# A change to a kernel

A Trainium2 kernel in Tile for eight cores. Each change is traced through the code before it is run; then its result is given, and at the end why.

## The inputs

From the reference program:

~~~python
kernel_name = 'mk_adj_preln_d4_adj_r2_e48ccd'
~~~

The reference program's inputs, by name, type and shape, before any split over the cores:

~~~text
x: bfloat16 [4096, 128]
adj: bfloat16 [4096, 4096]
L0_gnn_W_in: bfloat16 [128, 128]
L0_gnn_W_out: bfloat16 [128, 128]
L2_gnn_weight: bfloat16 [256, 128]
L3_gnn_W: bfloat16 [128, 128]
L3_gnn_b: bfloat16 [128]
~~~

## The kernel

This version passes the check below.

~~~python
from concourse import mybir
from concourse.masks import make_identity
BF = mybir.dt.bfloat16
F32 = mybir.dt.float32
ALU = mybir.AluOpType
ACT = mybir.ActivationFunctionType
CORES = ("core_a", "core_b", "hbm")
G = [list(range(8))]
EPS = 1e-5
def input_shard_spec():
    return {"x": (CORES, None), "adj": (CORES, None)}
def kernel(tc, ins, outs):
    nc = tc.nc
    x, adj, out = ins["x"], ins["adj"], outs[0]
    from contextlib import ExitStack
    with ExitStack() as ctx:
        sb = ctx.enter_context(tc.sbuf_pool(name="sb", bufs=1))
        wk = ctx.enter_context(tc.sbuf_pool(name="wk", bufs=3))
        ps = ctx.enter_context(tc.psum_pool(name="ps", bufs=1))
        A0 = [sb.tile([128, 512], BF, name=f"A0_{b}") for b in range(4)]
        A = [None] + [sb.tile([128, 4, 512], BF, name=f"A{s}") for s in range(1, 8)]
        AT = [sb.tile([128, 2, 512], BF, name=f"AT{j}") for j in range(14)]
        S7 = sb.tile([128, 16, 128], BF, name="S7")
        AT7 = sb.tile([128, 2, 512, 2], BF, name="BT")
        xs = sb.tile([128, 4, 128], BF, name="xs")
        wio = sb.tile([128, 256], BF, name="wio")
        wa = sb.tile([128, 128], BF, name="wa")
        wb = sb.tile([128, 128], BF, name="wb")
        w3 = sb.tile([128, 128], BF, name="w3")
        b3 = sb.tile([128, 2, 128], BF, name="b3")
        bb = sb.tile([128, 128], BF, name="bb")
        ones = sb.tile([128, 128], BF, name="ones")
        ftp = [sb.tile([128, 2, 128], BF, name=f"ftp{h}") for h in range(5)]
        ident = sb.tile([128, 128], BF, name="ident")
        ctx.enter_context(tc.manual_schedule(engines={mybir.EngineType.PE, mybir.EngineType.DVE, mybir.EngineType.Activation, mybir.EngineType.SP, mybir.EngineType.Pool}))
        nc.scalar.dma_start(out=wio[:, 0:128], in_=ins["L0_gnn_W_in"][:, :])
        nc.scalar.dma_start(out=wio[:, 128:256], in_=ins["L0_gnn_W_out"][:, :])
        nc.scalar.preload_act_table(ACT.Sqrt)
        make_identity(nc, ident[:])
        nc.sync.dma_start(out=xs[:], in_=x.rearrange("(p b) f -> p b f", b=4))
        av = adj.rearrange("(p b) j -> p b j", b=4)
        for b in range(4):
            nc.sync.dma_start(out=A0[b][:], in_=av[:, b, 0:512])
        for s in range(1, 8):
            nc.sync.dma_start(out=A[s][:], in_=av[:, :, s * 512:(s + 1) * 512])
        nc.sync.dma_start(out=S7[:], in_=adj.rearrange("(a g) (s k r) -> s k a g r", g=16, s=8, k=4)[7])
        nc.gpsimd.memset(b3[:], 0.0)
        nc.gpsimd.memset(ones[:], 1.0)
        for h in range(5):
            nc.gpsimd.memset(ftp[h][:], 0.0)
        warm = sb.tile([128, 512], BF, name="warm")
        nc.vector.memset(warm[:], 0.0)
        def bank(tag, bufs, shape=(128, 512), dt=F32):
            return ps.tile(list(shape), dt, name=tag, tag=tag, bufs=bufs)
        def keep_warm(n, cols=512):
            dump = bank("misc", 2)
            for _ in range(n):
                nc.tensor.matmul(dump[:, 0:cols], warm[:, 0:128], warm[:, 0:cols], start=True, stop=True)
        keep_warm(5)
        gall = sb.tile([128, 8, 516], BF, name="gall")
        rs0 = [sb.tile([128, 8, 258], BF, name=f"rs0_{h}") for h in range(2)]
        rs1 = [sb.tile([128, 8, 128], BF, name=f"rs1_{c}") for c in range(4)]
        h2a = [sb.tile([128, 8, 128], BF, name=f"h2a_{c}") for c in range(4)]
        h3a = [sb.tile([128, 8, 128], BF, name=f"h3a_{c}") for c in range(4)]
        x1a = [sb.tile([128, 8, 128], BF, name=f"x1a_{c}") for c in range(4)]
        fin = [sb.tile([128, 8, 256], BF, name=f"fin_{c}") for c in range(5)]
        bufs = [gall, *rs0, *rs1, *h2a, *h3a, *x1a, *fin]
        nsem = len(bufs)
        gi = sb.tile([128, 4, 129], BF, name="gi")
        go = sb.tile([128, 4, 129], BF, name="go")
        snd0 = [sb.tile([128, 8, 2, 129], BF, name=f"snd0_{h}") for h in range(2)]
        snd1 = [sb.tile([128, 8, 128], BF, name=f"snd1_{c}") for c in range(4)]
        h1 = [sb.tile([128, 128], BF, name=f"h1_{b}") for b in range(4)]
        h2 = [sb.tile([128, 128], BF, name=f"h2_{c}") for c in range(4)]
        h2T = [sb.tile([128, 128], BF, name=f"h2T_{c}") for c in range(4)]
        h3 = [sb.tile([128, 128], BF, name=f"h3_{c}") for c in range(4)]
        x1s = [sb.tile([128, 128], BF, name=f"x1s_{c}") for c in range(4)]
        xo = [sb.tile([128, 2, 128], BF, name=f"xo_{c}") for c in range(5)]
        xp = [sb.tile([128, 128], F32, name=f"xp_{b}") for b in range(4)]
        x1 = [sb.tile([128, 128], F32, name=f"x1_{b}") for b in range(4)]
        x2 = [sb.tile([128, 128], F32, name=f"x2_{b}") for b in range(4)]
        x3p = [sb.tile([128, 2, 128], F32, name=f"x3_{h}") for h in range(2)]
        x3 = [x3p[b // 2][:, b % 2, :] for b in range(4)]
        eps = sb.tile([128, 1], F32, name="eps")
        nc.vector.memset(eps[:], EPS)
        def layernorm_relu(dst, src):
            st = wk.tile([128, 6], F32, name="st", bufs=4)
            mv = wk.tile([128, 2], F32, name="mv", bufs=4)
            rstd = wk.tile([128, 1], F32, name="rstd", bufs=4)
            r = wk.tile([128, 128], F32, name="r", bufs=4)
            def variance():
                nc.vector.bn_aggr(mv[:], st[:])
                nc.scalar.activation(rstd[:], mv[:, 1:2], ACT.Sqrt, bias=eps[:])
            return [lambda: nc.vector.bn_stats(st[:], src),
                    variance,
                    lambda: nc.vector.tensor_scalar(r[:], src, mv[:, 0:1], 0.0, ALU.subtract, ALU.max),
                    lambda: nc.vector.reciprocal(rstd[:], rstd[:]),
                    lambda: nc.vector.tensor_scalar(dst, r[:], rstd[:], None, ALU.mult)]
        def weave(first, second=(), lag=0):
            first, second = list(first), list(second)
            for i in range(max(len(first), lag + len(second))):
                if i < len(first):
                    first[i]()
                if 0 <= i - lag < len(second):
                    second[i - lag]()
        h0 = sb.tile([128, 4, 128], BF, name="h0")
        h0T = sb.tile([128, 4, 128], BF, name="h0T")
        nc.vector.memset(gi[:, :, 128:129], 1.0)
        nc.vector.memset(go[:, :, 128:129], 1.0)
        st0 = wk.tile([128, 4, 6], F32, name="st0", bufs=1)
        mv0 = wk.tile([128, 4, 2], F32, name="mv0", bufs=1)
        rs = wk.tile([128, 4], F32, name="rs", bufs=1)
        nm = wk.tile([128, 2], F32, name="nm", bufs=1)
        r0 = wk.tile([128, 2, 128], F32, name="r0", bufs=1)
        for b in range(4):
            nc.vector.bn_stats(st0[:, b, :], xs[:, b, :])
        for b in range(4):
            nc.vector.bn_aggr(mv0[:, b, :], st0[:, b, :])
        nc.scalar.activation(rs[:], mv0[:, :, 1:2].rearrange("p b o -> p (b o)"), ACT.Sqrt, bias=eps[:])
        for b in range(2):
            nc.vector.tensor_scalar(r0[:, b, :], xs[:, b, :], mv0[:, b, 0:1], 0.0, ALU.subtract, ALU.max)
        nc.vector.reciprocal(rs[:], rs[:])
        nc.vector.scalar_tensor_tensor(nm[:], mv0[:, 2:4, 0:1].rearrange("p b o -> p (b o)"), -1.0, rs[:, 2:4], ALU.mult, ALU.mult)
        for b in range(2):
            nc.vector.tensor_scalar(h0[:, b, :], r0[:, b, :], rs[:, b:b + 1], None, ALU.mult)
        for b in range(2, 4):
            nc.scalar.activation(h0[:, b, :], xs[:, b, :], ACT.Relu, bias=nm[:, b - 2:b - 1], scale=rs[:, b:b + 1])
        def tile_of(s, bq, b):
            return A[s][:, b, bq:512:4] if s else A0[b][:, bq:512:4]
        def project(h):
            pt = bank("misc", 2, (128, 256), BF)
            for k in range(2):
                nc.tensor.transpose(pt[:, k * 128:(k + 1) * 128], h0[:, 2 * h + k, :], ident[:])
            nc.vector.tensor_copy(h0T[:, 2 * h:2 * h + 2, :], pt[:].rearrange("p (b f) -> p b f", b=2))
        def project2(h):
            pg = bank("med", 2)
            for k in range(2):
                nc.tensor.matmul(pg[:, k * 256:(k + 1) * 256], h0T[:, 2 * h + k, :], wio[:], start=True, stop=True)
            v = pg[:].rearrange("p (k w f) -> p k w f", k=2, w=2)
            nc.vector.tensor_copy(go[:, 2 * h:2 * h + 2, 0:128], v[:, :, 1, :])
            nc.scalar.copy(gi[:, 2 * h:2 * h + 2, 0:128], v[:, :, 0, :])
        with tc.collective(replica_groups=G, shared_outs=[t[:] for t in bufs], sems=nsem) as cc:
            sem = dict(zip([id(t) for t in bufs], cc.sems))
            def bcast(dst, src, part=slice(0, 128), **how):
                inc = cc.remote_dma_broadcast_einops(dst[part, :, :], src, remote_sem=sem[id(dst)], **how)
                cc.wait_inc(sem[id(dst)], inc, acquire=[dst[:]])
            AG = dict(repeat="R p f -> S p R f")
            A2A = dict(rearrange="R p S f -> S p R f")
            def partials(s, hb):
                pc = bank("med" if hb == 0 else "misc", 2, (128, 2, 129))
                for bb in range(2):
                    for b in range(4):
                        nc.tensor.matmul(pc[:, bb, :], tile_of(s, 2 * hb + bb, b), go[:, b, :], start=b == 0, stop=b == 3)
                if s == 7 and hb == 1:
                    nc.scalar.copy(snd0[hb][:, s, :, :], pc[:])
                else:
                    nc.vector.tensor_copy(snd0[hb][:, s, :, :], pc[:])
            def transposes(s, hb, eng):
                tp = bank("big", 4, (128, 2, 512), BF)
                for bb in range(2):
                    for b in range(4):
                        nc.tensor.transpose(tp[:, bb, b * 128:(b + 1) * 128], tile_of(s, 2 * hb + bb, b), ident[:])
                if eng == "v":
                    nc.vector.tensor_copy(AT[2 * s + hb][:], tp[:])
                else:
                    nc.scalar.copy(AT[2 * s + hb][:], tp[:])
            tp0 = [bank("big", 4, (128, 2, 512), BF) for _ in range(2)]
            for b in range(4):
                for bq in range(4):
                    nc.tensor.transpose(tp0[bq // 2][:, bq % 2, b * 128:(b + 1) * 128], tile_of(0, bq, b), ident[:])
            project(0)
            project(1)
            project2(0)
            project2(1)
            for hb in range(2):
                nc.scalar.copy(AT[hb][:], tp0[hb][:])
            transposes(1, 0, "s")
            transposes(1, 1, "s")
            bcast(gall, gi[:].rearrange("p b f -> p (b f)"), **AG)
            for s in range(8):
                if s > 3:
                    transposes(2 + (s - 4) // 2, s % 2, "s")
                for hb in range(2):
                    partials(s, hb)
            for hb in range(2):
                bcast(rs0[hb], snd0[hb][:].rearrange("p s b f -> p s (b f)"), **A2A)
            def at(j):
                return AT[j // 2][:, j % 2, :] if j < 28 else AT7[:, j // 2 - 14, :, j % 2]
            def transposes7(h):
                i = S7[:].rearrange("p g r -> p (g r)").bitcast(F32).rearrange("p (g c h) -> p h g c", g=16, h=2)[:, h]
                o = AT7[:, h].rearrange("p n w -> p (n w)").bitcast(F32).rearrange("p (b a k) -> p k b a", b=4, k=4)
                nc.vector.transpose(o, i)
            rsum = sb.tile([128, 4, 129], F32, name="rsum")
            d0 = sb.tile([128, 4], F32, name="d0")
            inv0 = sb.tile([128, 4], F32, name="inv0")
            inv1 = sb.tile([128, 4], F32, name="inv1")
            z = sb.tile([128, 4], F32, name="z")
            def l0_sum(h):
                t4 = wk.tile([128, 4, 258], BF, name="t4", bufs=2)
                t2 = wk.tile([128, 2, 258], BF, name="t2", bufs=2)
                return [lambda: nc.vector.tensor_add(t4[:], rs0[h][:, 0:4, :], rs0[h][:, 4:8, :]),
                        lambda: nc.vector.tensor_add(t2[:], t4[:, 0:2, :], t4[:, 2:4, :]),
                        lambda: nc.vector.tensor_add(rsum[:, 2 * h:2 * h + 2, :].rearrange("p b f -> p (b f)"), t2[:, 0, :], t2[:, 1, :])]
            def l1_degrees():
                degc = rsum[:, :, 128:129].rearrange("p b o -> p (b o)")
                nc.gpsimd.tensor_scalar(z[:], degc, 0.0, None, ALU.is_equal)
                nc.gpsimd.tensor_add(inv1[:], degc, z[:])
                nc.vector.reciprocal(inv1[:], inv1[:])
                nc.gpsimd.tensor_scalar(z[:], z[:], -1.0, 1.0, ALU.mult, ALU.add)
                nc.gpsimd.tensor_mul(inv1[:], inv1[:], z[:])
            for i in range(6):
                transposes(4 + i // 2, i % 2, "s" if i % 2 else "v")
                if i in (2, 4):
                    transposes7(i // 2 - 1)
            nc.scalar.dma_start(out=wa[:], in_=ins["L2_gnn_weight"][0:128, :])
            nc.scalar.dma_start(out=wb[:], in_=ins["L2_gnn_weight"][128:256, :])
            nc.scalar.dma_start(out=w3[:], in_=ins["L3_gnn_W"][:, :])
            nc.scalar.dma_start(out=b3[0:1, :, :], in_=ins["L3_gnn_b"][None, None, :].to_broadcast([1, 2, 128]))
            nc.scalar.dma_start(out=bb[:], in_=ins["L3_gnn_b"][None, :].to_broadcast([128, 128]))
            def l0_degrees(h):
                degc = rsum[:, 2 * h:2 * h + 2, 128:129].rearrange("p b o -> p (b o)")
                return [lambda: nc.vector.scalar_tensor_tensor(d0[:, 2 * h:2 * h + 2], degc, 0.0, degc, ALU.is_le, ALU.max),
                        lambda: nc.vector.reciprocal(inv0[:, 2 * h:2 * h + 2], d0[:, 2 * h:2 * h + 2])]
            def l0_x(b):
                nc.gpsimd.tensor_scalar(xp[b][:], rsum[:, b, 0:128], inv0[:, b:b + 1], None, ALU.mult)
                nc.gpsimd.tensor_add(xp[b][:], xp[b][:], xs[:, b, :])
            acc = []
            rd = [wk.tile([128, 1], F32, name="rd", bufs=4) for _ in range(4)]
            rd1 = [wk.tile([128, 1], F32, name="rd1", bufs=4) for _ in range(4)]
            for b in range(4):
                acc.append(bank("big", 4, (128, 129)) if b < 2 else bank("med", 2, (128, 129)))
                for j in range(32):
                    nc.tensor.matmul(acc[b][:], at(j)[:, b * 128:(b + 1) * 128], gall[:, j // 4, (j % 4) * 129:(j % 4 + 1) * 129],
                                     start=j == 0, stop=j == 31)
            def row_degree(b):
                deg = acc[b][:, 128:129]
                return [lambda: nc.vector.tensor_scalar(rd1[b][:], deg, 0.0, None, ALU.is_le),
                        lambda: nc.vector.scalar_tensor_tensor(rd[b][:], deg, 1.0, rd1[b][:], ALU.mult, ALU.max),
                        lambda: nc.vector.reciprocal(rd[b][:], rd[b][:])]
            def l0_chain(b):
                return [lambda: nc.vector.scalar_tensor_tensor(x1[b][:], acc[b][:, 0:128], rd[b][:], xp[b][:], ALU.mult, ALU.add),
                        *layernorm_relu(h1[b][:], x1[b][:])]
            x0 = [lambda: nc.vector.scalar_tensor_tensor(xp[0][:], rsum[:, 0, 0:128], inv0[:, 0:1], xs[:, 0, :], ALU.mult, ALU.add)]
            steps = {**{f"p{h}": l0_sum(h) for h in range(2)}, **{f"g{h}": l0_degrees(h) for h in range(2)}, "x0": x0,
                     **{f"r{b}": row_degree(b) for b in range(4)}, **{f"c{b}": l0_chain(b) for b in range(4)},
                     "x1": [lambda: l0_x(1)], "x2": [lambda: l0_x(2), lambda: l0_x(3)]}
            for k in ("p0 p0 p0 p1 g0 r0 g0 x1 r0 p1 r0 x0 p1 c0 g1 r1 c0 g1 x2 x2 r1 c0 r1 c0 c1 c0 c1 c0 c1 r2 c1 r2 c1 r2 c1 "
                      "c2 c2 c2 r3 c2 r3 c2 r3 c2 c3 c3 c3 c3 c3 c3").split():
                steps[k].pop(0)()
            l1_degrees()
            def l1_mm(pbs, c, b):
                for s in range(8):
                    nc.tensor.matmul(pbs[s // 4][:, s % 4 * 128:(s % 4 + 1) * 128], tile_of(s, c, b), h1[b][:],
                                     start=b == 0 and s % 4 == 0, stop=b == 3, skip_group_check=True)
            def l1_send(pbs, c):
                for hs in range(2):
                    dst = snd1[c][:, hs * 4:hs * 4 + 4, :]
                    src = pbs[hs][:].rearrange("p (s f) -> p s f", s=4)
                    if hs == 0 and c != 2:
                        nc.vector.tensor_copy(dst, src)
                    else:
                        nc.scalar.copy(dst, src)
                bcast(rs1[c], snd1[c][:], **A2A)
            def l1_sum(c):
                sm = bank("misc", 2, (128, 128))
                for r in range(8):
                    nc.tensor.matmul(sm[:], ident[:], rs1[c][:, r, :], start=r == 0, stop=r == 7)
                return [lambda: nc.vector.scalar_tensor_tensor(x2[c][:], sm[:], inv1[:, c:c + 1], x1[c][:], ALU.mult, ALU.add),
                        *layernorm_relu(h2[c][:], x2[c][:]),
                        lambda: bcast(h2a[c], h2[c][:], **AG)]
            def l1_sum_vector(c):
                u4 = wk.tile([128, 4, 128], BF, name="u4", bufs=1)
                u2 = wk.tile([128, 2, 128], BF, name="u2", bufs=1)
                u1 = wk.tile([128, 128], F32, name="u1", bufs=1)
                return [lambda: nc.vector.tensor_add(u4[:], rs1[c][:, 0:4, :], rs1[c][:, 4:8, :]),
                        lambda: nc.vector.tensor_add(u2[:], u4[:, 0:2, :], u4[:, 2:4, :]),
                        lambda: nc.vector.tensor_add(u1[:], u2[:, 0, :], u2[:, 1, :]),
                        lambda: nc.vector.scalar_tensor_tensor(x2[c][:], u1[:], inv1[:, c:c + 1], x1[c][:], ALU.mult, ALU.add),
                        *layernorm_relu(h2[c][:], x2[c][:]),
                        lambda: bcast(h2a[c], h2[c][:], **AG)]
            def l2_own(c):
                tr = bank("med", 2, (128, 128), BF)
                nc.tensor.transpose(tr[:], h2[c][:], ident[:])
                nc.scalar.copy(h2T[c][:], tr[:])
            ROWS = [(128, slice(0, 128), slice(b, b + 1)) for b in range(4)]
            class Pass:
                def __init__(self, src, pieces, evac):
                    self.pieces = pieces
                    self.F = [bank("big", 4, (128, bs.stop - bs.start, w)) for w, _, bs in pieces]
                    self.done = [0] * len(pieces)
                    self.src = src
                    self.evac = evac
                    self.ft = [None] * len(pieces)
                def run(self, i, *cs, part=range(8)):
                    w, rows, bs = self.pieces[i]
                    for c in cs:
                        for r in part:
                            j = 4 * r + c
                            rhs = at(j).rearrange("q (b p) -> q b p", b=4)[:, bs, rows]
                            nc.tensor.matmul(self.F[i][:], self.src[c][:, r, :], rhs,
                                             start=self.done[i] == 0, stop=self.done[i] == 31)
                            self.done[i] += 1
                    if self.done[i] == 32 and w < 128:
                        self.ft[i] = ftp[i]
                        if i == len(self.pieces) - 1:
                            nc.scalar.copy(self.ft[i][:, :, rows], self.F[i][:])
                        else:
                            nc.vector.tensor_copy(self.ft[i][:, :, rows], self.F[i][:])
                    elif self.done[i] == 32:
                        self.ft[i] = wk.tile([128, bs.stop - bs.start, w], BF, name=f"ft{w}_{bs.stop - bs.start}", bufs=4)
                        if self.evac == "s":
                            nc.scalar.copy(self.ft[i][:], self.F[i][:])
                        elif self.evac == "g":
                            nc.gpsimd.tensor_copy(self.ft[i][:], self.F[i][:])
                        else:
                            nc.vector.tensor_copy(self.ft[i][:], self.F[i][:])
            pbs = {c: [bank("big", 4) for _ in range(2)] for c in range(2)}
            for b in range(3):
                for c in range(2):
                    l1_mm(pbs[c], c, b)
            for c in range(2):
                l1_mm(pbs[c], c, 3)
                l1_send(pbs[c], c)
            pb2 = [bank("big", 4) for _ in range(2)]
            for b in range(4):
                l1_mm(pb2, 2, b)
            l1_send(pb2, 2)
            weave(l1_sum_vector(0))
            pb3 = [bank("big", 4) for _ in range(2)]
            for b in range(2):
                l1_mm(pb3, 3, b)
            sum1 = l1_sum(1)
            for b in range(2, 4):
                l1_mm(pb3, 3, b)
            l1_send(pb3, 3)
            sum2 = l1_sum(2)
            weave(sum1, sum2, 3)
            l2 = Pass(h2a, ROWS, "s")
            l2_pn = {}
            def l2_mm(b):
                l2_pn[b] = bank("med", 2, (128, 128))
                nc.tensor.matmul(l2_pn[b][:], h2T[b][:], wa[:], start=True, stop=False)
                nc.tensor.matmul(l2_pn[b][:], l2.ft[b][:, 0, :], wb[:], start=False, stop=True)
            def l2_post(b):
                return [lambda: nc.vector.tensor_add(x3[b], l2_pn[b][:], x2[b][:]),
                        *layernorm_relu(h3[b][:], x3[b]),
                        lambda: bcast(h3a[b], h3[b][:], **AG)]
            EARLY, LATE = range(6), range(6, 8)
            l2.run(0, 0)
            l2.run(1, 0)
            weave(l1_sum(3))
            l2.run(2, 0)
            l2_own(0)
            l2.run(3, 0)
            l2.run(0, 1)
            l2_own(1)
            l2.run(1, 1)
            l2.run(2, 1)
            l2_own(2)
            l2.run(3, 1)
            l2.run(0, 2)
            l2_own(3)
            l2.run(0, 3)
            l2.run(1, 2, part=EARLY)
            l2_mm(0)
            l2.run(1, 2, part=LATE)
            l2.run(1, 3)
            l2.run(2, 2, part=EARLY)
            l2_mm(1)
            post0, post1 = l2_post(0), l2_post(1)
            weave(post0, post1[:2], 4)
            l2.run(2, 2, part=LATE)
            l2.run(2, 3)
            weave(post1[2:])
            l2.run(3, 2, part=EARLY)
            l2_mm(2)
            l2.run(3, 2, part=LATE)
            l2.run(3, 3)
            l3 = Pass(h3a, ROWS, "v")
            l3.run(0, 0, part=EARLY)
            l2_mm(3)
            l3.run(0, 0, part=LATE)
            weave(l2_post(2), l2_post(3), 4)
            nc.scalar.preload_act_table(ACT.Silu)
            def l3_mm(pn, ft, bias):
                if bias:
                    nc.tensor.matmul(pn, ones[:], b3[:, 0, :], start=True, stop=False)
                nc.tensor.matmul(pn, ft, w3[:], start=not bias, stop=True)
            def l3a_out(b):
                pn = bank("med", 2, (128, 128))
                l3_mm(pn[:], l3.ft[b][:, 0, :], b == 3)
                pre = pn
                if b < 3:
                    pre = wk.tile([128, 128], F32, name="pre")
                    nc.vector.tensor_add(pre[:], pn[:], bb[:])
                nc.scalar.activation(x1s[b][:], pre[:], ACT.Silu)
                bcast(x1a[b], x1s[b][:], **AG)
            l3.run(1, 0)
            l3.run(0, 1)
            l3.run(1, 1)
            l3.run(2, 0, 1)
            l3.run(0, 2)
            l3.run(1, 2)
            l3.run(0, 3)
            l3.run(1, 3)
            l3a_out(0)
            l3.run(2, 2)
            l3a_out(1)
            l3.run(2, 3)
            l3.run(3, 0)
            l3a_out(2)
            l3.run(3, 1, 2, 3)
            cuts = [(0, 0, 64), (0, 64, 128), (2, 0, 64), (2, 64, 96), (2, 96, 128)]
            l4 = Pass(x1a, [(hi - lo, slice(lo, hi), slice(b, b + 2)) for b, lo, hi in cuts], "v")
            x3b = sb.tile([128, 2, 128], BF, name="x3b")
            nc.gpsimd.tensor_copy(x3b[:], x3p[1][:])
            l4.run(0, 0)
            l3a_out(3)
            def l3b_bias():
                pn = bank("med", 2, (128, 2, 128))
                nc.tensor.matmul(pn[:], ones[:], b3[:], start=True, stop=False, skip_group_check=True)
                return pn
            def l3b_out(i):
                w, rows, bs = l4.pieces[i]
                pn = l4_pn[bs.start // 2]
                last = i == len(cuts) - 1
                sl = wk.tile([128, 2, 128], BF if last else F32, name="sl_last" if last else "sl")
                res = x3b if last else x3p[bs.start // 2]
                for k in range(2):
                    nc.tensor.matmul(pn[:, k, :], l4.ft[i][:, k, :], w3[:], start=False, stop=True, skip_group_check=True)
                nc.scalar.activation(sl[rows, :, :], pn[rows, :, :], ACT.Silu)
                nc.vector.tensor_add(xo[i][rows, :, :], sl[rows, :, :], res[rows, :, :])
                bcast(fin[i], xo[i][rows, :, :].rearrange("p k f -> p (k f)"), part=rows, **AG)
            def store(i, queue=nc.sync):
                w, rows, bs = l4.pieces[i]
                queue.dma_start(out=out.rearrange("(r p b) f -> p r b f", r=8, b=4)[rows, :, bs, :],
                                  in_=fin[i][rows, :, :].rearrange("p r (b f) -> p r b f", b=2))
            l4.run(1, 0)
            l4_pn = [l3b_bias() for _ in range(2)]
            for c in range(1, 3):
                for i in range(2):
                    l4.run(i, c)
            l4.run(0, 3)
            l4.run(1, 3)
            l4.run(2, 0)
            l3b_out(0)
            store(0)
            l4.run(2, 1)
            l3b_out(1)
            store(1)
            l4.run(2, 2, 3)
            l4.run(3, 0)
            l4.run(3, 1)
            l3b_out(2)
            l4.run(3, 2, 3)
            l4.run(4, 0)
            l4.run(4, 1)
            l3b_out(3)
            store(3)
            l4.run(4, 2, 3)
            l3b_out(4)
            store(2, nc.scalar)
            store(4)
~~~

## The check

Each version is built for the chip and then run in the instruction-level simulator with its race detector on. The run must end, and the outputs must be finite and agree with the reference within bounds. A version can fail by a data race, a semaphore race, a deadlock, NaN or inf, wrong values, a read of memory that it has not written, or a refusal by the build. The simulator fills memory that was never written with NaN and refuses most reads of bytes that still belong to an earlier tile. Tile gives a tile its slot at its first write; tiles of one tag take their slots in the order in which the code first writes them, while other ready work may be reordered; a deadlock over slots is found when the kernel is built.

## Change 1, to the kernel above

~~~diff
--- before.py
+++ after.py
@@ -19,9 +19,10 @@
         ps = ctx.enter_context(tc.psum_pool(name="ps", bufs=1))
         A0 = [sb.tile([128, 512], BF, name=f"A0_{b}") for b in range(4)]
         A = [None] + [sb.tile([128, 4, 512], BF, name=f"A{s}") for s in range(1, 8)]
-        AT = [sb.tile([128, 2, 512], BF, name=f"AT{j}") for j in range(14)]
-        S7 = sb.tile([128, 16, 128], BF, name="S7")
-        AT7 = sb.tile([128, 2, 512, 2], BF, name="BT")
+        AT = [sb.tile([128, 2, 512], BF, name=f"AT{j}") for j in range(12)]
+        AT6 = sb.tile([128, 4, 256], BF, name="CT6")
+        SW = {(s, b): sb.tile([128, 4, 128], BF, name=f"SW{s}_{b}") for s, b in ((7, 0), (7, 1), (7, 2), (7, 3), (6, 2), (6, 3))}
+        BT = {7: sb.tile([128, 2, 512, 2], BF, name="BT7"), 6: sb.tile([128, 2, 256, 2], BF, name="BT6")}
         xs = sb.tile([128, 4, 128], BF, name="xs")
         wio = sb.tile([128, 256], BF, name="wio")
         wa = sb.tile([128, 128], BF, name="wa")
@@ -43,7 +44,8 @@
             nc.sync.dma_start(out=A0[b][:], in_=av[:, b, 0:512])
         for s in range(1, 8):
             nc.sync.dma_start(out=A[s][:], in_=av[:, :, s * 512:(s + 1) * 512])
-        nc.sync.dma_start(out=S7[:], in_=adj.rearrange("(a g) (s k r) -> s k a g r", g=16, s=8, k=4)[7])
+        def load_sw(s, b):
+            nc.scalar.dma_start(out=SW[s, b][:], in_=adj.rearrange("(a k2 b) (s k r) -> s b k a k2 r", k2=4, b=4, s=8, k=4)[s, b])
         nc.gpsimd.memset(b3[:], 0.0)
         nc.gpsimd.memset(ones[:], 1.0)
         for h in range(5):
@@ -176,20 +178,38 @@
                 nc.scalar.copy(AT[hb][:], tp0[hb][:])
             transposes(1, 0, "s")
             transposes(1, 1, "s")
+            load_sw(7, 0)
+            load_sw(7, 1)
             bcast(gall, gi[:].rearrange("p b f -> p (b f)"), **AG)
             for s in range(8):
                 if s > 3:
                     transposes(2 + (s - 4) // 2, s % 2, "s")
                 for hb in range(2):
                     partials(s, hb)
+            for sb_ in ((7, 2), (7, 3), (6, 2), (6, 3)):
+                load_sw(*sb_)
             for hb in range(2):
                 bcast(rs0[hb], snd0[hb][:].rearrange("p s b f -> p s (b f)"), **A2A)
-            def at(j):
-                return AT[j // 2][:, j % 2, :] if j < 28 else AT7[:, j // 2 - 14, :, j % 2]
-            def transposes7(h):
-                i = S7[:].rearrange("p g r -> p (g r)").bitcast(F32).rearrange("p (g c h) -> p h g c", g=16, h=2)[:, h]
-                o = AT7[:, h].rearrange("p n w -> p (n w)").bitcast(F32).rearrange("p (b a k) -> p k b a", b=4, k=4)
-                nc.vector.transpose(o, i)
+            def at(j, bs):
+                if j >= 28 or j >= 24 and bs.start >= 2:
+                    first = 0 if j >= 28 else 256
+                    v = BT[j // 4][:, j % 4 // 2, bs.start * 128 - first:bs.stop * 128 - first, j % 2]
+                elif j >= 24:
+                    v = AT6[:, j % 4, bs.start * 128:bs.stop * 128]
+                else:
+                    v = AT[j // 2][:, j % 2, bs.start * 128:bs.stop * 128]
+                return v.rearrange("q (b p) -> q b p", p=128)
+            def transposes_v(s, b):
+                lo = b * 128 - (0 if s == 7 else 256)
+                i = SW[s, b][:].rearrange("p g r -> p (g r)").bitcast(F32).rearrange("p (k c h) -> p h k c", k=4, h=2)
+                o = BT[s][:].rearrange("p h n w -> p (h n w)").bitcast(F32).rearrange("p (h n) -> p h n", h=2)[:, :, lo:lo + 128]
+                nc.vector.transpose(o.rearrange("p h (a k) -> p h k a", k=4), i)
+            def transposes6():
+                tp = bank("big", 4, (128, 4, 256), BF)
+                for bq in range(4):
+                    for b in range(2):
+                        nc.tensor.transpose(tp[:, bq, b * 128:(b + 1) * 128], tile_of(6, bq, b), ident[:])
+                nc.scalar.copy(AT6[:], tp[:])
             rsum = sb.tile([128, 4, 129], F32, name="rsum")
             d0 = sb.tile([128, 4], F32, name="d0")
             inv0 = sb.tile([128, 4], F32, name="inv0")
@@ -208,10 +228,9 @@
                 nc.vector.reciprocal(inv1[:], inv1[:])
                 nc.gpsimd.tensor_scalar(z[:], z[:], -1.0, 1.0, ALU.mult, ALU.add)
                 nc.gpsimd.tensor_mul(inv1[:], inv1[:], z[:])
-            for i in range(6):
+            for i in range(4):
                 transposes(4 + i // 2, i % 2, "s" if i % 2 else "v")
-                if i in (2, 4):
-                    transposes7(i // 2 - 1)
+            transposes6()
             nc.scalar.dma_start(out=wa[:], in_=ins["L2_gnn_weight"][0:128, :])
             nc.scalar.dma_start(out=wb[:], in_=ins["L2_gnn_weight"][128:256, :])
             nc.scalar.dma_start(out=w3[:], in_=ins["L3_gnn_W"][:, :])
@@ -228,9 +247,10 @@
             rd = [wk.tile([128, 1], F32, name="rd", bufs=4) for _ in range(4)]
             rd1 = [wk.tile([128, 1], F32, name="rd1", bufs=4) for _ in range(4)]
             for b in range(4):
-                acc.append(bank("big", 4, (128, 129)) if b < 2 else bank("med", 2, (128, 129)))
-                for j in range(32):
-                    nc.tensor.matmul(acc[b][:], at(j)[:, b * 128:(b + 1) * 128], gall[:, j // 4, (j % 4) * 129:(j % 4 + 1) * 129],
+                acc.append(bank("med" if b < 2 else "misc", 2, (128, 129)))
+            for b, lo, hi in ((0, 0, 32), (1, 0, 32), (2, 0, 24), (3, 0, 24), (2, 24, 32), (3, 24, 32)):
+                for j in range(lo, hi):
+                    nc.tensor.matmul(acc[b][:], at(j, slice(b, b + 1))[:, 0, :], gall[:, j // 4, (j % 4) * 129:(j % 4 + 1) * 129],
                                      start=j == 0, stop=j == 31)
             def row_degree(b):
                 deg = acc[b][:, 128:129]
@@ -243,9 +263,10 @@
             x0 = [lambda: nc.vector.scalar_tensor_tensor(xp[0][:], rsum[:, 0, 0:128], inv0[:, 0:1], xs[:, 0, :], ALU.mult, ALU.add)]
             steps = {**{f"p{h}": l0_sum(h) for h in range(2)}, **{f"g{h}": l0_degrees(h) for h in range(2)}, "x0": x0,
                      **{f"r{b}": row_degree(b) for b in range(4)}, **{f"c{b}": l0_chain(b) for b in range(4)},
+                     "t": [lambda k=k: transposes_v(*k) for k in SW],
                      "x1": [lambda: l0_x(1)], "x2": [lambda: l0_x(2), lambda: l0_x(3)]}
-            for k in ("p0 p0 p0 p1 g0 r0 g0 x1 r0 p1 r0 x0 p1 c0 g1 r1 c0 g1 x2 x2 r1 c0 r1 c0 c1 c0 c1 c0 c1 r2 c1 r2 c1 r2 c1 "
-                      "c2 c2 c2 r3 c2 r3 c2 r3 c2 c3 c3 c3 c3 c3 c3").split():
+            for k in ("t t p0 p0 p0 p1 g0 r0 g0 x1 r0 p1 r0 x0 p1 c0 g1 r1 c0 g1 x2 x2 r1 c0 r1 c0 t c1 c0 c1 t c0 c1 c1 t c1 t c1 "
+                      "r2 r2 r2 c2 r3 c2 r3 c2 r3 c2 c3 c2 c3 c2 c3 c3 c3 c3").split():
                 steps[k].pop(0)()
             l1_degrees()
             def l1_mm(pbs, c, b):
@@ -296,7 +317,7 @@
                     for c in cs:
                         for r in part:
                             j = 4 * r + c
-                            rhs = at(j).rearrange("q (b p) -> q b p", b=4)[:, bs, rows]
+                            rhs = at(j, bs)[:, :, rows]
                             nc.tensor.matmul(self.F[i][:], self.src[c][:, r, :], rhs,
                                              start=self.done[i] == 0, stop=self.done[i] == 31)
                             self.done[i] += 1
~~~

### Trace

1. The diff, hunk by hunk.
 - Tiles: `AT` falls from 14 to 12. `S7` and `AT7` go. `AT6` [128,4,256], six `SW` tiles [128,4,128] and `BT[7]`, `BT[6]` come in.
 - The one `S7` load on the sync queue becomes `load_sw(s, b)` on the scalar queue.
 - `load_sw(7,0)` and `(7,1)` are issued before the `gall` broadcast, the other four after the partials.
 - `at(j)` becomes `at(j, bs)`. `transposes7` becomes `transposes_v(s, b)`, and `transposes6()` is new.
 - The loop of six transposes becomes four plus `transposes6()`. The two `transposes7` calls inside it go.
 - `acc` moves to tags `med` and `misc`, and its matmul order becomes six (b, lo, hi) runs.
 - `steps` gains `"t"`, and the order string is rewritten.
 - `Pass.run` uses `at(j, bs)[:, :, rows]`.

2. Space. Per partition, two `AT` tiles (4 KiB), `S7` (4 KiB) and `AT7` (4 KiB) leave. `AT6` (2 KiB), six `SW` (6 KiB), `BT7` (4 KiB) and `BT6` (2 KiB) come. Growth is 2 KiB, which is small.

3. Do the loads address the right bytes? Rows are 512 = 32·4·4 as `(a k2 b)`, and columns are 4096 = 8·4·128 as `(s k r)`. Indexing `[s, b]` leaves k=4, a=32, k2=4, r=128. That walks 128 partitions (p = 32k+a) of 512 elements, the size of `SW[s, b]`. Every byte of the tile is written, and the last dim is contiguous. This closes.

4. Does the vector transpose place elements where `at` looks?
 - Input: 64 fp32 words per k2, split `(k c h)` with c=32, h=2, so the view is [128,2,4,32].
 - Output: `lo` = b·128 for s=7, or b·128−256 for s=6. `(a k)` gives n = lo + 4a + k2, and the view is [128,2,4,32] too.
 - In a 32×32 block, source partition 32k+a and word c go to partition 32k+c and position a. The row is 16a+4·k2+b, whose index within block b is 4a+k2, matching n.
 - The column is 128k + 4c + 2h + w = 4(32k+c) + (2h+w). `tile_of` takes `bq:512:4`, so partition q=32k+c and bq=2h+w.
 - `at` reads `BT[j // 4][:, j % 4 // 2, ..., j % 2]`, that is h and w from bq. They agree, and the blocks are the VectorE transpose the Trainium skill describes as 32×32 only.
 - For j=26, bs=slice(2,3): `first`=256, so positions 0:128 of `BT[6]`, written by `SW[6,2]`. For bs=slice(2,4): 0:256. In range.

5. Is `AT6` complete? `transposes6` writes `tp` [128,4,256] bf16, 2 KiB and one bank, for bq 0..3 and b 0..1, then copies all of it. `at` with j=24..27 and bs.start<2 reads `AT6[:, j % 4, ...]`. Layer 4 uses slices (0,2) and (2,4), so none straddles. `AT[12]` and later are never indexed: `transposes` now runs s up to 5, index 2·5+1=11. Closed.

6. Does the order string pop the right counts? `t` appears 2+1+1+1+1=6 times, for six `SW` keys in the order (7,0), (7,1), (7,2), (7,3), (6,2), (6,3). `c0` to `c3` appear six times each, `r0` to `r3` three each, `p0` and `p1` three, `g0` and `g1` two. No list is popped empty.

7. PSUM tags: `acc` 0 and 1 take `med`, 2 and 3 take `misc`, two slots each. Their last earlier holders, the `pc` tiles, are copied out by instructions written earlier. The next holders, `l1_sum` in `misc` and `l2_own` in `med`, come after the `c` steps that read `acc`. No cycle appears, and each `acc` has its own bank, so the interleaved groups do not clear each other.

8. Who writes `BT[7]` before its first read? The only writer is `nc.vector.transpose(o..., i)` inside `transposes_v`. Its only caller is `"t": [lambda k=k: transposes_v(*k) for k in SW]`. Those lambdas run in `steps[k].pop(0)()`, in the loop that stands after the `acc` loop. The removed loop had called `transposes7(0)` and `transposes7(1)` before `acc`, and the replacement `for i in range(4)` plus `transposes6()` writes no `BT`.

9. Run the `acc` loop as written.
 - First run (0, 0, 32): j=0 reads `AT[0]`, j=23 reads `AT[11]`, j=24 reads `AT6`, all written earlier.
 - j=28 gives `at(28, slice(0,1))` = `BT[7][:, 0, 0:128, 0]`. At that line no instruction has been emitted that writes `BT[7]`.
 - Runs (1, 0, 32), (2, 24, 32) and (3, 24, 32) do the same, with `BT[6]` as well for b=2, 3 at j=24..27.

10. Could the tracker still make the matmul wait for the later transpose? Dependencies are taken from the history of accesses as instructions are traced. A read with no earlier write gets no producer, while the later vector write is held behind that read as a write after read. The PE order is also manual, `manual_schedule` naming PE and DVE, so the matmul at j=28 comes where it was written. The deferral in `steps` is a plain Python call, with no lazy effect on the `acc` matmuls, which were emitted already.

11. Could reversal by data flow rescue it? `r0` reads `acc[0]`, whose group stops at j=31, so DVE waits for PE, while the first two `t` steps stand before that on DVE. Even if they finished early in time, nothing orders them before the matmul, and the tracked order is the opposite one. No other line fills `BT`: the memsets cover `b3`, `ones`, `ftp`, `warm` and `eps` only. `BT` has a single buffer under its own name, so no older contents count either.

12. Weighing. Layout, counts, space and banks hold. The fault that is met on every schedule is the read of `BT[7]` by the layer 0 matmul at b=0, j=28, before anything has written it. NaN in `acc` would be its consequence, so it ranks behind the read itself. The forecast is a read of unwritten memory.

Verdict before the run: it reads memory that it has not written, or goes out of bounds (chance of passing: 4 in 100).

### Result

The version read memory that it had not written, or went out of bounds.

~~~text
concourse.bass_interp.WorkerFailure: Worker process crashed during simulation: 1 (exit code 1), 2 (exit code 1), 3 (exit code 1), 4 (exit code 1), 5 (exit code 1), 6 (exit code 1), 7 (exit code 1), 8 (exit code 1)
Worker 1 raised RuntimeError: Attempt to read data for sbuf tensor BT7_133 (id: 36) accessed memory that's uninitialized
(The other workers' errors are in this exception's `raised`, and on stderr.)
~~~

## Trying a fix

Steps 8 and 9 found it: all 8 workers crash, and worker 1's `BT7_133` is `BT[7]`, read at j=28 before any `transposes_v`. The repair must emit each `acc` run after its blocks' transposes; running them from the same order string keeps the late `t` steps.

~~~diff
--- before.py
+++ after.py
@@ -249,5 +249,5 @@
             for b in range(4):
                 acc.append(bank("med" if b < 2 else "misc", 2, (128, 129)))
-            for b, lo, hi in ((0, 0, 32), (1, 0, 32), (2, 0, 24), (3, 0, 24), (2, 24, 32), (3, 24, 32)):
+            def acc_mm(b, lo, hi):
                 for j in range(lo, hi):
                     nc.tensor.matmul(acc[b][:], at(j, slice(b, b + 1))[:, 0, :], gall[:, j // 4, (j % 4) * 129:(j % 4 + 1) * 129],
@@ -265,7 +265,8 @@
                      **{f"r{b}": row_degree(b) for b in range(4)}, **{f"c{b}": l0_chain(b) for b in range(4)},
                      "t": [lambda k=k: transposes_v(*k) for k in SW],
+                     "m": [lambda m=m: acc_mm(*m) for m in ((0, 0, 32), (1, 0, 32), (2, 0, 24), (3, 0, 24), (2, 24, 32), (3, 24, 32))],
                      "x1": [lambda: l0_x(1)], "x2": [lambda: l0_x(2), lambda: l0_x(3)]}
-            for k in ("t t p0 p0 p0 p1 g0 r0 g0 x1 r0 p1 r0 x0 p1 c0 g1 r1 c0 g1 x2 x2 r1 c0 r1 c0 t c1 c0 c1 t c0 c1 c1 t c1 t c1 "
-                      "r2 r2 r2 c2 r3 c2 r3 c2 r3 c2 c3 c2 c3 c2 c3 c3 c3 c3").split():
+            for k in ("t t m m m m p0 p0 p0 p1 g0 r0 g0 x1 r0 p1 r0 x0 p1 c0 g1 r1 c0 g1 x2 x2 r1 c0 r1 c0 t c1 c0 c1 t c0 c1 c1 t c1 t c1 "
+                      "m m r2 r2 r2 c2 r3 c2 r3 c2 r3 c2 c3 c2 c3 c2 c3 c3 c3 c3").split():
                 steps[k].pop(0)()
             l1_degrees()
~~~

Blocks 0 and 1 of `BT[7]` are written before the first two runs; the runs from j=24 for b=2 and 3 follow all six `t`. Six `m` match six runs, PE keeps its order, and every `r` follows its group's last matmul, so no wait cycle appears. The remaining risk is an error in the transpose views or loads that the crash hid, though steps 3 and 4 checked those addresses. Chance of passing: 88 in 100.

The patched version passed the check.

The pass confirms that no read of `BT` meets unwritten bytes any more and that the load and transpose views that the crash could have hidden agree with the reference; the patched version was not run on a chip. It cures the order, adds no wait beyond those of the matmuls for the transposes that write what they read, and keeps the whole change. The last two `m` keep PE waiting for late `t` steps. Calling all six `transposes_v` before the old loop would also do, but would give up their late place on DVE.

## Why change 1 failed

The deciding rule is that a read gets no producer from a write traced later; that write is itself held behind the read. Tile takes dependencies from the accesses in the order in which the Python calls emit them. Before the change, both calls of `transposes7` stood in the loop ahead of the `acc` matmuls, so each read of the old tile had its producer.

A chip would be harmed too: nothing orders the transposes before these matmuls, so layer 0 would sum whatever SBUF held (not run).

The trace in hindsight. Steps 8 and 9 decided it, and step 10 rightly shut off the idea that the tracker would wait for a later write.

Recounted: six `t` for six `SW` keys; six pops for each `c`, three for each `r` and `p`, two for each `g`; growth 2 KiB (14 KiB in, 12 KiB out); `BT[6]` at 0:128 for j=26, block 2.

One sentence of step 11 is false: the memsets do not cover `b3`, `ones`, `ftp`, `warm` and `eps` only, since `gi[:, :, 128:129]` and `go[:, :, 128:129]` are memset too. None of these fills `BT`, so the step's conclusion stands. The patched version, which keeps the layout, the `AT6` split and the bank tags, bears out the conclusions of steps 3 to 7 in the simulator.

To carry over. When a producer call is moved, for instance into a list of deferred lambdas, find the line that now emits it (here the pop) and check that it comes before the emission of every read that needs what it writes, whether that read is called directly or deferred too.
